# A change to a kernel

A Trainium2 kernel in Tile for eight cores. Each change is traced through the code before it is run; then its result is given, and at the end why.

## The inputs

From the reference program:

~~~python
kernel_name = 'mk_xattn_seq_d1_seqx_r2_40f633'
~~~

The reference program's inputs, by name, type and shape, before any split over the cores:

~~~text
x: bfloat16 [2, 2048, 640]
ctx_2048: bfloat16 [2, 154, 1024]
fside_S_0: bfloat16 [2048]
L0_xattn_W_q: bfloat16 [640, 640]
L0_xattn_W_k: bfloat16 [1024, 640]
L0_xattn_W_v: bfloat16 [1024, 640]
L0_xattn_W_k_ip: bfloat16 [1024, 640]
L0_xattn_W_v_ip: bfloat16 [1024, 640]
L0_xattn_W_out: bfloat16 [640, 640]
L0_xattn_b_out: bfloat16 [640]
~~~

## The kernel

This version passes the check below.

~~~python
from concourse import mybir
import concourse.bass as bass
from concourse.libnrt import PhysicalAddress, get_dma_mask_from_physical, logical_to_physical_core_id
F32 = mybir.dt.float32
BF = mybir.dt.bfloat16
AF = mybir.ActivationFunctionType
ALU = mybir.AluOpType
AX = mybir.AxisListType
ET = mybir.EngineType
EPS2 = 1e-24
LNS = 2.0 ** 20
SCALE = 32 ** -0.5
ZMIN, ZMAX = 1e-6, 1e15
RNMAX = (EPS2 * LNS) ** -0.5
GROUPS = [list(range(8))]
QUARTER = ("core_b", "hbm")
def input_shard_spec():
    return {
        "x": ("core_a", QUARTER, None),
        "ctx_2048": ("core_a", None, None),
        "fside_S_0": (QUARTER,),
        "L0_xattn_W_k": (None, QUARTER),
        "L0_xattn_W_v": (None, QUARTER),
        "L0_xattn_W_k_ip": (None, QUARTER),
        "L0_xattn_W_v_ip": (None, QUARTER),
    }
def _phys(arm, rank):
    base = arm.logical - arm.logical % 8
    return logical_to_physical_core_id(base + rank, arm.node_id_4, trn_type="TRN2")
def kernel(tc, ins, outs):
    nc = tc.nc
    out = outs[0]
    x = ins["x"].rearrange("b s c -> (b s) c").rearrange("(p k) c -> p k c", k=4)
    ctx = ins["ctx_2048"].rearrange("b t e -> (b t) e")
    out_t = out.rearrange("b s c -> (b s) c").rearrange("(r p k) c -> p r k c", p=128, k=4)
    with (
        tc.sbuf_pool(name="const", bufs=1) as cp,
        tc.sbuf_pool(name="work", bufs=2) as wp,
        tc.sbuf_pool(name="prod", bufs=8) as ep,
        tc.sbuf_pool(name="exact", bufs=1) as fp,
        tc.psum_pool(name="psc", bufs=2) as psc,
        tc.psum_pool(name="pgm", bufs=2) as pgm,
        tc.psum_pool(name="pgl", bufs=1) as pgl,
        tc.psum_pool(name="pvz", bufs=1) as pvz,
        tc.psum_pool(name="pmi", bufs=1) as pmi,
        tc.manual_schedule(engines={ET.PE, ET.Activation, ET.DVE, ET.Pool, ET.SP}),
    ):
        def ct(shape, dt, name):
            return cp.tile(shape, dt, name=name)
        V, A, T, P = nc.vector, nc.scalar, nc.tensor, nc.gpsimd
        ctxm = ct([128, 1024], BF, "ctxm")
        ctxl = ct([26, 1024], BF, "ctxl")
        wk, wv, wki, wvi = (ct([128, 8, 160], BF, n) for n in ("wk", "wv", "wki", "wvi"))
        wq = ct([128, 5, 640], BF, "wq")
        wout = ct([128, 5, 640], BF, "wout")
        xs = ct([128, 4, 640], BF, "xs")
        mask = ct([128, 4], BF, "mask")
        nc.sync.dma_start(out=ctxm[:], in_=ctx[0:128, :])
        nc.scalar.dma_start(out=ctxl[:], in_=ctx[128:154, :])
        for t, n in ((wk, "L0_xattn_W_k"), (wv, "L0_xattn_W_v"), (wki, "L0_xattn_W_k_ip"), (wvi, "L0_xattn_W_v_ip")):
            nc.sync.dma_start(out=t[:], in_=ins[n].rearrange("(p k) c -> p k c", k=8))
        nc.sync.dma_start(out=xs[:], in_=x)
        nc.sync.dma_start(out=wq[:], in_=ins["L0_xattn_W_q"].rearrange("(p k) c -> p k c", k=5))
        nc.sync.dma_start(out=mask[:], in_=ins["fside_S_0"].rearrange("(p k) -> p k", k=4))
        warm = ct([128, 512], BF, "warm")
        V.memset(warm[:], 0.0)
        ident = ct([128, 128], BF, "ident")
        P.memset(ident[:], 0.0)
        P.affine_select(out=ident[:], in_=ident[:], compare_op=ALU.not_equal, fill=1.0,
                        base=0, pattern=[[-1, 128]], channel_multiplier=1)
        ones = ct([128, 1], BF, "ones")
        kbd = ct([128, 5, 128], BF, "kbd")
        kip = ct([128, 5, 16], BF, "kip")
        vipt = ct([128, 480], BF, "vipt")
        gbd = ct([128, 128], BF, "gbd")
        bdv = ct([128, 5, 148], BF, "bdv")
        g2ml = ct([128, 32], BF, "g2ml")
        bdone = ct([128, 4], BF, "bdone")
        vmm = ct([128, 20, 37], BF, "vmm")
        V.memset(ones[:], 1.0)
        for t in (kbd, kip, vipt, gbd, g2ml, bdone):
            V.memset(t[:], 0.0)
        zsel = ct([128, 4], BF, "zsel")
        V.tensor_copy(zsel[:], ident[:, 22:128:32])
        for j in range(4):
            V.memset(bdone[32 * j:32 * j + 22, j:j + 1], 1.0)
            V.memset(gbd[32 * j:32 * j + 22, 32 * j + 22:32 * j + 23], 1.0)
        V.memset(g2ml[:, 22:23], 1.0)
        P.memset(bdv[:], 0.0)
        P.memset(vmm[:, :, 36:37], 1.0)
        for j in range(4):
            P.memset(bdv[32 * j:32 * j + 22, :, 37 * j + 36:37 * j + 37], 1.0)
        A.preload_act_table_set("natural_log_exp_and_others")
        pw = psc.tile([128, 512], F32, name="sc")
        for _ in range(8):
            T.matmul(pw[:], lhsT=warm[:, 0:128], rhs=warm[:], start=True, stop=True)
        junk = ct([26, 1024], BF, "junk")
        ssq = ct([26, 1], F32, "ssq")
        A.activation(junk[:], ctxl[:], AF.Square, accum_out=ssq[:])
        V.tensor_scalar(ssq[:], ssq[:], EPS2, None, ALU.max)
        rip = ct([26, 1], F32, "rip")
        A.activation(rip[:], ssq[:], AF.Ln, scale=LNS)
        A.activation(rip[:], rip[:], AF.Exp, scale=-0.5)
        rsel = ct([26, 4], BF, "rsel")
        V.tensor_scalar(rsel[:], ident[0:26, 22:26], rip[:], LNS ** 0.5, ALU.mult, ALU.mult)
        one26 = ct([26, 128], BF, "one26")
        V.memset(one26[:], 1.0)
        sel = ct([22, 4, 32], BF, "sel")
        V.memset(sel[:], 0.0)
        V.tensor_copy(sel[:, :, 0:22], ident[0:22, 0:22].unsqueeze(1).to_broadcast([22, 4, 22]))
        ctxT = ct([128, 8, 154], BF, "ctxT")
        for hf in range(4):
            pt = (psc if hf % 2 else pgm).tile([128, 2, 154], BF, name="sc" if hf % 2 else "gm")
            for k2 in range(2):
                k = hf * 2 + k2
                T.transpose(pt[:, k2, 0:128], ctxm[:, k::8], ident[:])
                T.transpose(pt[:, k2, 128:154], ctxl[:, k::8], ident[0:26, 0:26])
            (A.copy if hf % 2 else V.tensor_copy)(ctxT[:, 2 * hf:2 * hf + 2, :], pt[:])
        kA = ct([128, 158], BF, "kA")
        kB = ct([32, 158], BF, "kB")
        vms = ct([128, 160], BF, "vms")
        vls = ct([22, 160], BF, "vls")
        pk = pvz.tile([128, 158], F32, name="vza")
        pk5 = pvz.tile([32, 158], F32, name="vzb")
        for dst, c0, c1 in ((pk, 0, 128), (pk5, 128, 160)):
            for k in range(8):
                T.matmul(dst[:, 0:150], lhsT=wk[:, k, c0:c1], rhs=ctxT[:, k, 0:150], start=k == 0, stop=k == 7)
        pv = psc.tile([128, 160], F32, name="sc")
        pvl = psc.tile([22, 160], F32, name="sc")
        for k in range(8):
            T.matmul(pv[:], lhsT=ctxT[:, k, 0:128], rhs=wv[:, k, :], start=k == 0, stop=k == 7)
        A.copy(vms[:], pv[:])
        for k in range(8):
            T.matmul(pvl[:], lhsT=ctxT[:, k, 128:150], rhs=wv[:, k, :], start=k == 0, stop=k == 7)
        V.tensor_copy(vls[:], pvl[:])
        for w, lo in ((wki, 150), (wvi, 154)):
            for dst, c0, c1 in ((pk, 0, 128), (pk5, 128, 160)):
                for k in range(8):
                    T.matmul(dst[:, lo:lo + 4], lhsT=w[:, k, c0:c1], rhs=ctxT[:, k, 150:154], start=k == 0, stop=k == 7)
        V.tensor_copy(kA[:], pk[:])
        A.copy(kB[:], pk5[:])
        kT = ct([128, 5, 158], BF, "kT")
        vm4 = ct([128, 640], BF, "vm4")
        vl4 = ct([22, 640], BF, "vl4")
        recv = [ct([128, 8, 640], BF, f"recv{i}") for i in range(4)]
        mine = [ct([128, 640], BF, f"mine{i}") for i in range(4)]
        with tc.collective(replica_groups=GROUPS, shared_outs=[kT[:], vm4[:], vl4[:], *[r[:] for r in recv]], sems=6) as cc:
            for arm in tc.SwitchCoreId([ET.Pool]):
                r = arm.logical % 8
                b, q = r // 4, r % 4
                me = _phys(arm, r)
                taken = 0
                transfers = []
                for q2 in range(4):
                    to = _phys(arm, b * 4 + q2)
                    pa = PhysicalAddress.from_phys(to, node_id=arm.node_id_4)
                    free = get_dma_mask_from_physical(me, to) & ~taken
                    es = [e for e in range(16) if free >> e & 1][:4]
                    assert len(es) == 4
                    m = sum(1 << e for e in es)
                    taken |= m
                    def D(ap):
                        return bass.Dst(ap, rid=pa.rid, pnc=pa.pnc, write_sem=cc.sems[4].sem)
                    pieces = [([vms[:]], [D(vm4[:, 160 * q:160 * q + 160])]),
                              ([vls[:]], [D(vl4[:, 160 * q:160 * q + 160])])]
                    for n in range(5):
                        g, j = divmod(5 * q + n, 4)
                        src = kA[32 * n:32 * n + 32, :] if n < 4 else kB[:]
                        pieces.append(([src], [D(kT[32 * j:32 * j + 32, g, :])]))
                    transfers.append(bass.RemoteDMATransfer(dma_engine_mask=m, pieces=pieces))
                cc.remote_dma_fused(transfers)
            P.memset(wout[0:1, 0, 0:1], 0.0)
            nc.sync.dma_start(out=wout[:], in_=ins["L0_xattn_W_out"].rearrange("(g p) c -> p g c", g=5))
            us = ct([81, 640], BF, "us")
            nc.sync.dma_start(out=us[80:81, :], in_=ins["L0_xattn_b_out"][:].unsqueeze(0))
            cc.wait_inc(cc.sems[4], 16, acquire=[kT[:], vm4[:], vl4[:]])
            xT = ct([128, 5, 512], BF, "xT")
            def xtr(k):
                pool, name = ((psc, "sc"), (psc, "sc"), (pvz, "vza"), (pvz, "vzb"), (psc, "sc"))[k]
                pt = pool.tile([128, 512], BF, name=name)
                for st in range(4):
                    T.transpose(pt[:, st * 128:(st + 1) * 128], xs[:, st, k::5], ident[:])
                (V.tensor_copy if k % 2 == 0 else A.copy)(xT[:, k, :], pt[:])
            xtr(0)
            pgx = pgm.tile([22, 26], F32, name="gm")
            for k in range(8):
                T.matmul(pgx[:], lhsT=ctxT[:, k, 128:150], rhs=ctxT[:, k, 128:154], start=k == 0, stop=k == 7)
            gls = ct([22, 26], BF, "gls")
            V.tensor_copy(gls[:], pgx[:])
            xtr(1)
            prip = pmi.tile([128, 4], F32, name="mi")
            T.matmul(prip[:], lhsT=one26[:], rhs=rsel[:], start=True, stop=True)
            ripb = ct([128, 4], F32, "ripb")
            V.tensor_copy(ripb[:], prip[:])
            xtr(2)
            xtr(3)
            pr = pgl.tile([128, 26], F32, name="gl")
            T.matmul(pr[:], lhsT=sel[:].rearrange("p a b -> p (a b)"), rhs=gls[:], start=True, stop=True)
            xtr(4)
            qT = ct([128, 5, 512], BF, "qT")
            def qproj(g):
                pq = (pgm if g == 0 else pmi).tile([128, 512], F32, name="gm" if g == 0 else "mi")
                for k in range(5):
                    T.matmul(pq[:], lhsT=wq[:, k, 128 * g:128 * g + 128], rhs=xT[:, k, :], start=k == 0, stop=k == 4)
                V.tensor_copy(qT[:, g, :], pq[:])
            for j in range(4):
                R = slice(32 * j, 32 * j + 32)
                V.tensor_copy(kbd[R, :, 32 * j:32 * j + 22], kT[R, :, 128:150])
            qproj(0)
            for j in range(4):
                R = slice(32 * j, 32 * j + 32)
                V.tensor_copy(gbd[R, 32 * j:32 * j + 22], pr[R, 0:22])
            gmm = ct([128, 128], BF, "gmm")
            def gram():
                pg = pgm.tile([128, 154], F32, name="gm")
                for k in range(8):
                    T.matmul(pg[:], lhsT=ctxT[:, k, 0:128], rhs=ctxT[:, k, 0:154], start=k == 0, stop=k == 7)
                V.tensor_scalar(g2ml[:, 0:22], pg[:, 128:150], 2.0, None, ALU.mult)
                V.tensor_copy(gmm[:], pg[:, 0:128])
                V.tensor_tensor(vmm[:, :, 32:36], pg[:, 150:154].unsqueeze(1).to_broadcast([128, 20, 4]), ripb[:].unsqueeze(1).to_broadcast([128, 20, 4]), ALU.mult)
                for j in range(4):
                    R = slice(32 * j, 32 * j + 32)
                    V.tensor_tensor(bdv[R, :, 37 * j + 32:37 * j + 36], pr[R, 22:26].unsqueeze(1).to_broadcast([32, 5, 4]), ripb[R].unsqueeze(1).to_broadcast([32, 5, 4]), ALU.mult)
            P.tensor_copy(vmm[:, :, 0:32], vm4[:].rearrange("p (h d) -> p h d", d=32))
            vlv = vl4[:].rearrange("p (g j d) -> p g j d", j=4, d=32)
            for j in range(4):
                R = slice(32 * j, 32 * j + 32)
                P.tensor_copy(bdv[32 * j:32 * j + 22, :, 37 * j:37 * j + 32], vlv[:, :, j, :])
            for j in range(4):
                R = slice(32 * j, 32 * j + 32)
                P.tensor_copy(kip[R, :, 4 * j:4 * j + 4], kT[R, :, 150:154])
            for j in range(4):
                R = slice(32 * j, 32 * j + 32)
                P.tensor_copy(vipt[R].rearrange("p (g c) -> p g c", c=96)[:, :, 4 * j:4 * j + 4], kT[R, :, 154:158])
            maskf = ct([128, 4], F32, "maskf")
            P.tensor_copy(maskf[:], mask[:])
            pipt = [ct([128, 81], BF, f"pip{n}") for n in range(2)]
            for t in pipt:
                P.memset(t[:, 80:81], 1.0)
            def build_us(hf):
                C = slice(320 * hf, 320 * hf + 320)
                pu = (psc if hf else pmi).tile([80, 320], F32, name="sc" if hf else "mi")
                for g in range(5):
                    T.matmul(pu[:], lhsT=vipt[:, 80 * g:80 * g + 80], rhs=wout[:, g, C], start=g == 0, stop=g == 4)
                V.tensor_copy(us[0:80, C], pu[:])
            em = [ct([128, 4, 512], BF, f"em{g}") for g in range(5)]
            eL = ct([128, 5, 512], BF, "eL")
            pL = ct([128, 5, 512], BF, "pL")
            pd0 = [ct([128, 4, 128], BF, f"pd0_{g}") for g in range(5)]
            rows = lambda i: slice(128 * i, 128 * i + 128)
            flat = lambda t: t.rearrange("p a b -> p (a b)")
            st_ = [dict() for _ in range(4)]
            def scores(g):
                ts = [pool.tile([128, 512], F32, name=name) for pool, name in ((psc, "sc"), (psc, "sc"), (pvz, "vza"), (pvz, "vzb"))]
                for j, t in enumerate(ts):
                    R = slice(32 * j, 32 * j + 32)
                    T.matmul(t[:], lhsT=kT[R, g, 0:128], rhs=qT[R, g, :], start=True, stop=True)
                for j, t in enumerate(ts):
                    A.activation(em[g][:, j, :], t[:], AF.Exp, scale=SCALE)
            def scores_left(g):
                t = pgm.tile([128, 512], F32, name="gm")
                T.matmul(t[:], lhsT=kbd[:, g, :], rhs=qT[:, g, :], start=True, stop=True)
                A.activation(eL[:, g, :], t[:], AF.Exp, scale=SCALE)
            def gram_left(g):
                gl = pgl.tile([128, 512], F32, name="gl")
                for j in range(4):
                    T.matmul(gl[32 * j:32 * j + 32, :], lhsT=g2ml[:], rhs=em[g][:, j, :], start=True, stop=False, skip_group_check=True)
                T.matmul(gl[:], lhsT=gbd[:], rhs=eL[:, g, :], start=False, stop=True, skip_group_check=True)
                V.tensor_tensor(pL[:, g, :], gl[:], eL[:, g, :], ALU.mult)
            def vz_of(i, g):
                S = st_[i]
                return (S["vza"], g) if g < 3 else (S["vzb"], g - 3)
            def gram_main(i, g, later=False):
                e = em[g][:, :, rows(i)]
                gm = pgm.tile([128, 4, 128], F32, name="gm")
                T.matmul(gm[:], lhsT=gmm[:], rhs=e, start=True, stop=True)
                st_[i]["pd", g] = pd = pd0[g] if i == 0 else ep.tile([128, 4, 128], BF, name="pd")
                if g in (0, 2):
                    gb = ep.tile([128, 4, 128], BF, name="gb")
                    A.copy(gb[:], gm[:])
                    P.tensor_tensor(pd[:], gb[:], e, ALU.mult)
                elif later:
                    return lambda: V.tensor_tensor(pd[:], gm[:], e, ALU.mult)
                else:
                    V.tensor_tensor(pd[:], gm[:], e, ALU.mult)
            def values(i, g):
                S = st_[i]
                if g == 0 and "vza" not in S:
                    S["vza"] = pvz.tile([128, 492], F32, name="vza")
                if g == 3 and "vzb" not in S:
                    S["vzb"] = pvz.tile([128, 428], F32, name="vzb")
                vz, gg = vz_of(i, g)
                ao = 444 if g < 3 else 296
                v = vz[:, 148 * gg:148 * gg + 148]
                T.matmul(v, lhsT=eL[:, g, rows(i)], rhs=bdv[:, g, :], start=gg == 0, stop=False, skip_group_check=True)
                for j in range(4):
                    T.matmul(v[:, 37 * j:37 * j + 37], lhsT=em[g][:, j, rows(i)], rhs=vmm[:, 4 * g + j, :], start=False, stop=True, skip_group_check=True)
                T.matmul(vz[:, ao + 16 * gg:ao + 16 * gg + 16], lhsT=qT[:, g, rows(i)], rhs=kip[:, g, :], start=False, stop=True, skip_group_check=True)
            def s_main(i, g):
                S = st_[i]
                if g == 0:
                    S["S"] = psc.tile([128, 20], F32, name="sc")
                pd = S["pd", g]
                for j in range(4):
                    c = 4 * g + j
                    T.matmul(S["S"][:, c:c + 1], lhsT=pd[:, j, :], rhs=ones[:], start=c == 0, stop=False, skip_group_check=True)
            def s_left(i):
                for g in range(5):
                    T.matmul(st_[i]["S"][:, 4 * g:4 * g + 4], lhsT=pL[:, g, rows(i)], rhs=bdone[:], start=False, stop=True, skip_group_check=True)
            okb = ct([128, 80], BF, "okb")
            def zsums(zs, g):
                for i in range(4):
                    c = 16 * g + 4 * i
                    T.matmul(zs[:, c:c + 4], lhsT=pL[:, g, rows(i)], rhs=zsel[:], start=c == 0, stop=True, skip_group_check=True)
            def zcheck(zs, c0, c1):
                zc = zs[:, c0:c1]
                ok = ct([128, c1 - c0], F32, f"ok{c0}")
                V.tensor_scalar(ok[:], zc, ZMIN, None, ALU.is_ge)
                V.scalar_tensor_tensor(okb[:, c0:c1], zc, ZMAX, ok[:], ALU.is_le, ALU.mult)
            def zcount():
                pc = pmi.tile([1, 80], F32, name="mi")
                T.matmul(pc[:], lhsT=ones[:], rhs=okb[:], start=True, stop=True)
                cnt = ct([1, 1], mybir.dt.int32, "cnt")
                with nc.allow_low_precision(reason="whole numbers up to 10240"):
                    V.tensor_reduce(cnt[:], pc[:], axis=AX.X, op=ALU.add)
                return cnt
            def exact(cnt):
                n_ok = nc.values_load(cnt[:], engines=(ET.PE, ET.Activation, ET.DVE, ET.Pool))
                with tc.If(n_ok < 10240, preferred_fallthrough_block=True):
                    for g in range(5):
                        t = psc.tile([128, 512], F32, name="sc")
                        T.matmul(t[:], lhsT=kbd[:, g, :], rhs=qT[:, g, :], start=True, stop=True)
                        low = fp.tile([128, 512], F32, name="low")
                        V.tensor_copy(low[:], t[:])
                        for j in range(4):
                            R, RL = slice(32 * j, 32 * j + 32), slice(32 * j, 32 * j + 22)
                            t = psc.tile([128, 512], F32, name="sc")
                            T.matmul(t[:], lhsT=kT[R, g, 0:128], rhs=qT[R, g, :], start=True, stop=True)
                            raw, mxa, lft, mxl = (fp.tile([128, 512], F32, name=n) for n in ("raw", "mxa", "lft", "mxl"))
                            V.tensor_copy(raw[:], t[:])
                            P.memset(lft[:], -3e38)
                            P.tensor_copy(lft[0:22], low[RL])
                            P.partition_all_reduce(mxl[:], lft[:], 128, bass.bass_isa.ReduceOp.max)
                            P.partition_all_reduce(mxa[:], raw[:], 128, bass.bass_isa.ReduceOp.max)
                            V.tensor_tensor(mxa[:], mxa[:], mxl[:], ALU.max)
                            V.tensor_tensor(raw[:], raw[:], mxa[:], ALU.subtract)
                            V.tensor_tensor(low[RL], low[RL], mxa[RL], ALU.subtract)
                            A.activation(em[g][:, j, :], raw[:], AF.Exp, scale=SCALE)
                        A.activation(eL[:, g, :], low[:], AF.Exp, scale=SCALE)
                        gram_left(g)
                        gram_main(0, g)
                        values(0, g)
                    run(norm(0, 0), norm(0, 1))
            def state(i):
                S = st_[i]
                for n, sh, dt in (("zr", [128, 20], F32), ("zr2", [128, 20], F32), ("sn", [128, 20, 4], F32), ("rn", [128, 20], F32),
                                  ("at", [128, 20, 32], BF), ("asb", [128, 20, 4], F32)):
                    S[n] = wp.tile(sh, dt, name=n)
            def norm(i, part):
                S = st_[i]
                vz, h0, nh = (S["vzb"], 12, 8) if part else (S["vza"], 0, 12)
                H = slice(h0, h0 + nh)
                t = vz[:, 0:37 * nh].rearrange("p (h c) -> p h c", c=37)
                zr = S["zr"]
                def over_z(dst, src, w):
                    V.tensor_tensor(dst, src, zr[:, H].unsqueeze(2).to_broadcast([128, nh, w]), ALU.mult)
                return [lambda: V.reciprocal(zr[:, H], t[:, :, 36]),
                        lambda: V.tensor_copy(S["asb"][:, H, :], vz[:, 37 * nh:41 * nh].rearrange("p (h n) -> p h n", n=4)),
                        lambda: V.tensor_tensor(S["zr2"][:, H], zr[:, H], zr[:, H], ALU.mult),
                        lambda: over_z(S["sn"][:, H, :], t[:, :, 32:36], 4),
                        lambda: over_z(S["at"][:, H, :], t[:, :, 0:32], 32)]
            def norms(i):
                rn = st_[i]["rn"]
                V.scalar_tensor_tensor(rn[:], st_[i]["S"][:], 1e-30, st_[i]["zr2"][:], ALU.max, ALU.mult)
                A.activation(rn[:], rn[:], AF.Ln, scale=LNS)
                A.activation(rn[:], rn[:], AF.Exp, scale=-0.5)
            def fuse(i):
                S = st_[i]
                f = wp.tile([128, 20, 4], F32, name="f")
                mx = wp.tile([128, 20], F32, name="mx")
                S["pe"] = pe = wp.tile([128, 20, 4], F32, name="pe")
                def last():
                    V.tensor_tensor(f[:], f[:], mx[:].unsqueeze(2).to_broadcast([128, 20, 4]), ALU.subtract)
                    A.activation(pe[:], f[:], AF.Exp, scale=0.5 * LNS ** 0.5)
                return [lambda: V.scalar_tensor_tensor(f[:], S["rn"][:].unsqueeze(2).to_broadcast([128, 20, 4]), RNMAX, S["sn"][:], ALU.min, ALU.mult),
                        lambda: V.scalar_tensor_tensor(f[:], S["asb"][:], 2.0 * SCALE * LNS ** -0.5, f[:], ALU.mult, ALU.add),
                        lambda: V.tensor_reduce(mx[:], f[:], axis=AX.X, op=ALU.max),
                        last]
            def ip_probs(i):
                S = st_[i]
                sm = wp.tile([128, 20], F32, name="sm")
                pip = pipt[i % 2][:, 0:80].rearrange("p (h n) -> p h n", n=4)
                return [lambda: V.tensor_reduce(sm[:], S["pe"][:], axis=AX.X, op=ALU.add),
                        lambda: V.reciprocal(sm[:], sm[:]),
                        lambda: V.scalar_tensor_tensor(pip, S["pe"][:], maskf[:, i:i + 1], sm[:].unsqueeze(2).to_broadcast([128, 20, 4]), ALU.mult, ALU.mult)]
            def run(*lists):
                for k in range(max(map(len, lists))):
                    for ops in lists:
                        if k < len(ops):
                            ops[k]()
            def tr_at(i):
                S = st_[i]
                pt = psc.tile([128, 5, 128], BF, name="sc")
                atf = flat(S["at"][:])
                for g in range(5):
                    T.transpose(pt[:, g, :], atf[:, 128 * g:128 * g + 128], ident[:])
                S["aT"] = aT = wp.tile([128, 5, 128], BF, name="aT")
                A.copy(aT[:], pt[:])
            def tr_ip(i):
                S = st_[i]
                pt = psc.tile([81, 128], BF, name="sc")
                T.transpose(pt[:], pipt[i % 2][:], ident[:])
                S["pT"] = pT = wp.tile([81, 128], BF, name="pT")
                A.copy(pT[:], pt[:])
            def residual(i, hf):
                S = st_[i]
                if i == 3:
                    po = pvz.tile([128, 320], F32, name="vzb" if hf else "vza")
                else:
                    po = (pgl if hf else pmi).tile([128, 320], F32, name="gl" if hf else "mi")
                S["po", hf] = po
                if i > 1:
                    T.matmul(po[:], lhsT=ident[:], rhs=xs[:, i, 320 * hf:320 * hf + 320], start=True, stop=False)
            def outproj(i, hf):
                S = st_[i]
                for g in range(5):
                    T.matmul(S["po", hf][:], lhsT=S["aT"][:, g, :], rhs=wout[:, g, 320 * hf:320 * hf + 320], start=i < 2 and g == 0, stop=False)
            def outproj_ip(i, hf):
                S = st_[i]
                C = slice(320 * hf, 320 * hf + 320)
                po = S["po", hf]
                T.matmul(po[:], lhsT=S["pT"][:], rhs=us[:, C], start=False, stop=True)
                if i > 1:
                    (V.tensor_copy if hf or i == 2 else A.copy)(mine[i][:, C], po[:])
                else:
                    tmp = wp.tile([128, 320], F32, name="tmp")
                    A.copy(tmp[:], po[:])
                    P.tensor_tensor(mine[i][:, C], tmp[:], xs[:, i, C], ALU.add)
            def send(i, parts=((0, 640),)):
                for arm in tc.SwitchCoreId([ET.Pool, ET.SP]):
                    r = arm.logical % 8
                    root = _phys(arm, 0)
                    masks = [get_dma_mask_from_physical(_phys(arm, q), root) for q in range(8)]
                    arrivals = sum(bin(m).count("1") for m in masks[1:])
                    for n, (c0, c1) in enumerate(parts):
                        C = slice(c0, c1)
                        if r == 0:
                            nc.sync.dma_start(out=out_t[:, 0, i, C], in_=mine[i][:, C])
                        else:
                            pa = PhysicalAddress.from_phys(root, node_id=arm.node_id_4)
                            cc.remote_dma(recv[i][:, r, C], mine[i][:, C], remote_sem=cc.sems[i + 2 * n], pid=pa.pnc,
                                          routing_id=pa.rid, dma_engine_mask=masks[r])
                    if r == 0:
                        for n, (c0, c1) in enumerate(parts):
                            C = slice(c0, c1)
                            cc.wait_inc(cc.sems[i + 2 * n], arrivals, acquire=[recv[i][:, :, C]])
                            nc.sync.dma_start(out=out_t[:, 1:8, i, C], in_=recv[i][:, 1:8, C])
            def keep_busy(n):
                pw = psc.tile([128, 512], F32, name="sc")
                for _ in range(n):
                    T.matmul(pw[:], lhsT=warm[:, 0:128], rhs=warm[:], start=True, stop=True)
            qproj(1)
            for g in range(5):
                scores(g)
                scores_left(g)
                if g:
                    gram_left(g - 1)
                else:
                    gram()
                if g < 3:
                    qproj(g + 2)
                elif g == 3:
                    build_us(0)
            build_us(1)
            state(0)
            gram_left(4)
            gram_main(0, 0)
            values(0, 0)
            zs = psc.tile([128, 80], F32, name="sc")
            for g in range(5):
                zsums(zs, g)
            zcheck(zs, 0, 80)
            gram_main(0, 1)
            values(0, 1)
            cnt = zcount()
            gram_main(0, 2)
            values(0, 2)
            gram_main(0, 3)
            values(0, 3)
            gram_main(0, 4)
            values(0, 4)
            exact(cnt)
            run(norm(0, 0))
            run(norm(0, 1))
            gram_main(1, 0)
            for g in range(4):
                s_main(0, g)
            values(1, 0)
            values(1, 1)
            for i in range(1, 4):
                p = i - 1
                state(i)
                s_main(p, 4)
                s_left(p)
                norms(p)
                gram_main(i, 1)
                values(i, 2)
                tr_at(p)
                gram_main(i, 2)
                run(fuse(p), norm(i, 0)[:4])
                gram_main(i, 3)
                values(i, 3)
                residual(p, 0)
                outproj(p, 0)
                run(ip_probs(p), norm(i, 0)[4:])
                gram_main(i, 4)
                values(i, 4)
                residual(p, 1)
                outproj(p, 1)
                s_main(i, 0)
                s_main(i, 1)
                if i < 3:
                    values(i + 1, 0)
                tr_ip(p)
                if i < 3:
                    gram_main(i + 1, 0)
                    values(i + 1, 1)
                s_main(i, 2)
                s_main(i, 3)
                run(norm(i, 1))
                if i < 3:
                    outproj_ip(p, 0)
                    outproj_ip(p, 1)
                    send(p)
            s_main(3, 4)
            s_left(3)
            norms(3)
            outproj_ip(2, 0)
            outproj_ip(2, 1)
            send(2)
            tr_at(3)
            residual(3, 0)
            residual(3, 1)
            outproj(3, 0)
            outproj(3, 1)
            run(fuse(3))
            run(ip_probs(3))
            tr_ip(3)
            outproj_ip(3, 0)
            outproj_ip(3, 1)
            send(3, ((0, 320), (320, 640)))
~~~

## The check

Each version is built for the chip and then run in the instruction-level simulator with its race detector on. The run must end, and the outputs must be finite and agree with the reference within bounds. A version can fail by a data race, a semaphore race, a deadlock, NaN or inf, wrong values, a read of memory that it has not written, or a refusal by the build. The simulator fills memory that was never written with NaN and refuses most reads of bytes that still belong to an earlier tile. Tile gives a tile its slot at its first write; tiles of one tag take their slots in the order in which the code first writes them, while other ready work may be reordered; a deadlock over slots is found when the kernel is built.

## Change 1, to the kernel above

~~~diff
--- before.py
+++ after.py
@@ -60,7 +60,9 @@
         for t, n in ((wk, "L0_xattn_W_k"), (wv, "L0_xattn_W_v"), (wki, "L0_xattn_W_k_ip"), (wvi, "L0_xattn_W_v_ip")):
             nc.sync.dma_start(out=t[:], in_=ins[n].rearrange("(p k) c -> p k c", k=8))
         nc.sync.dma_start(out=xs[:], in_=x)
-        nc.sync.dma_start(out=wq[:], in_=ins["L0_xattn_W_q"].rearrange("(p k) c -> p k c", k=5))
+        wq_t = ins["L0_xattn_W_q"].rearrange("(p k) c -> p k c", k=5)
+        nc.sync.dma_start(out=wq[:, :, 0:256], in_=wq_t[:, :, 0:256])
+        nc.sync.dma_start(out=wq[:, :, 256:640], in_=wq_t[:, :, 256:640])
         nc.sync.dma_start(out=mask[:], in_=ins["fside_S_0"].rearrange("(p k) -> p k", k=4))
         warm = ct([128, 512], BF, "warm")
         V.memset(warm[:], 0.0)
@@ -121,24 +123,29 @@
         vms = ct([128, 160], BF, "vms")
         vls = ct([22, 160], BF, "vls")
         pk = pvz.tile([128, 158], F32, name="vza")
-        pk5 = pvz.tile([32, 158], F32, name="vzb")
-        for dst, c0, c1 in ((pk, 0, 128), (pk5, 128, 160)):
-            for k in range(8):
-                T.matmul(dst[:, 0:150], lhsT=wk[:, k, c0:c1], rhs=ctxT[:, k, 0:150], start=k == 0, stop=k == 7)
+        for k in range(8):
+            T.matmul(pk[:, 0:150], lhsT=wk[:, k, 0:128], rhs=ctxT[:, k, 0:150], start=k == 0, stop=k == 7)
         pv = psc.tile([128, 160], F32, name="sc")
-        pvl = psc.tile([22, 160], F32, name="sc")
         for k in range(8):
             T.matmul(pv[:], lhsT=ctxT[:, k, 0:128], rhs=wv[:, k, :], start=k == 0, stop=k == 7)
         A.copy(vms[:], pv[:])
+        p4 = pvz.tile([128, 160], F32, name="vzb")
         for k in range(8):
-            T.matmul(pvl[:], lhsT=ctxT[:, k, 128:150], rhs=wv[:, k, :], start=k == 0, stop=k == 7)
-        V.tensor_copy(vls[:], pvl[:])
-        for w, lo in ((wki, 150), (wvi, 154)):
-            for dst, c0, c1 in ((pk, 0, 128), (pk5, 128, 160)):
-                for k in range(8):
-                    T.matmul(dst[:, lo:lo + 4], lhsT=w[:, k, c0:c1], rhs=ctxT[:, k, 150:154], start=k == 0, stop=k == 7)
+            for c0, w, lhsT, rhs in ((0, 22, ctxT[:, k, 128:150], wv[:, k, :]), (32, 4, ctxT[:, k, 150:154], wvi[:, k, :]),
+                                     (64, 4, ctxT[:, k, 150:154], wki[:, k, :]), (96, 32, wk[:, k, 128:160], ctxT[:, k, 0:150])):
+                T.matmul(p4[c0:c0 + w, 0:rhs.shape[-1]], lhsT=lhsT, rhs=rhs, start=k == 0, stop=k == 7, skip_group_check=True,
+                         tile_position=(0, c0))
+        ipn = ct([68, 160], BF, "ipn")
+        V.tensor_copy(ipn[64:68, :], p4[64:68, :])
+        V.tensor_copy(ipn[32:36, :], p4[32:36, :])
+        V.tensor_copy(vls[:], p4[0:22, :])
+        V.tensor_copy(kB[:, 0:150], p4[96:128, 0:150])
+        pi = pgl.tile([32, 8], F32, name="gl")
+        for c0, lo in ((64, 0), (32, 4)):
+            for dst, a0, a1 in ((pk[:, 150 + lo:154 + lo], 0, 128), (pi[:, lo:lo + 4], 128, 160)):
+                T.matmul(dst, lhsT=ipn[c0:c0 + 4, a0:a1], rhs=ident[c0:c0 + 4, c0:c0 + 4], start=True, stop=True, skip_group_check=True)
         V.tensor_copy(kA[:], pk[:])
-        A.copy(kB[:], pk5[:])
+        V.tensor_copy(kB[:, 150:158], pi[:])
         kT = ct([128, 5, 158], BF, "kT")
         vm4 = ct([128, 640], BF, "vm4")
         vl4 = ct([22, 640], BF, "vl4")
@@ -474,20 +481,20 @@
             build_us(1)
             state(0)
             gram_left(4)
+            gram_main(0, 1)
             gram_main(0, 0)
             values(0, 0)
             zs = psc.tile([128, 80], F32, name="sc")
             for g in range(5):
                 zsums(zs, g)
             zcheck(zs, 0, 80)
-            gram_main(0, 1)
+            gram_main(0, 3)
             values(0, 1)
             cnt = zcount()
+            gram_main(0, 4)
+            values(0, 2)
             gram_main(0, 2)
-            values(0, 2)
-            gram_main(0, 3)
             values(0, 3)
-            gram_main(0, 4)
             values(0, 4)
             exact(cnt)
             run(norm(0, 0))
~~~

### Trace

**Step 1. Hunks in the diff's order.**
- The `wq` load becomes two DMAs on `nc.sync`, columns 0:256 and 256:640.
- `pk5` (tag `vzb`) and `pvl` (tag `sc`) go. `pk` keeps tag `vza`, with only `wk[:, k, 0:128]` in columns 0:150.
- A new `p4` [128,160] F32 takes tag `vzb`. Four products go to partitions 0, 32, 64 and 96 with `tile_position=(0, c0)`.
- A new SBUF tile `ipn` [68,160] BF is written at partitions 64:68 and 32:36. `vls` and `kB[:, 0:150]` are copied from `p4`.
- A new `pi` [32,8] F32 takes tag `gl`. Four K=4 matmuls against pieces of `ident` fill `pk[:, 150:158]` and `pi`. `kB[:, 150:158]` comes from `pi`.
- The `gram_main(0, ·)` order becomes 1, 0, 3, 4, 2, interleaved with `values` 0 to 4.

**Step 2. The wq split.** Columns 0:256 and 256:640 cover 640 with no overlap. `qproj(g)` reads `wq[:, k, 128*g:128*g+128]`: g=0 and g=1 lie in the first piece, while g=2, 3 and 4 lie in the second. Each read depends on its own piece, and source and destination shapes agree. Closed.

**Step 3. Do the four groups in `p4` clear one another's bits?** At k=0 all four matmuls have `start=True`. Their outputs are 0:22, 32:36, 64:68 and 96:128, one quadrant each. The Trainium skill's PSUM page gives the cleared region as the bank times the quadrants written, so group 96 starting after group 0 leaves quadrant 0 alone. At k=1 the matmuls add, at k=4 likewise, and k=7 ends them. All four use 128 rows at row position 0 and differ in column tile, which that page allows in one bank on disjoint partitions. Widths are 160, 160, 160 and 150, so one row of 640 bytes fits a bank.

**Step 4. What is read from `p4` and `ipn`?** The reads `p4[64:68, :]`, `p4[32:36, :]`, `p4[0:22, :]` and `p4[96:128, 0:150]` are exactly the written areas. `ipn` rows 0:32 and 36:64 are never written, but the matmuls read only `ipn[64:68]` and `ipn[32:36]`. VectorE has one PSUM input in each copy, and the outputs are in SBUF. No unwritten read is found.

**Step 5. Are the values right?** For c0=64, `p4[64+n, a]` is the sum of ctx[150+n] times `wki[:, a]`. The matmul gives sum over p of `ipn[64+p, a] * ident[64+p, 64+n]`, which is `ipn[64+n, a]`, in `pk[a, 150+n]`. For c0=32 it uses `wvi` and lands at 154+n. In `pi`, columns 0:4 are K and 4:8 are V, and they go to `kB[:, 150:158]`. The only rounding is to BF, as in the former copies, and an identity product keeps it. `start=True` on `pk[:, 150:154]` clears only bits over that bank; the finished data in 0:150 stays.

**Step 6. Which array rows do the K=4 matmuls use?** The row tile follows the start partition of the operands. In issue order:
1. `pk[:, 150:154]` from partitions 64:68, row tile 64.
2. `pi[:, 0:4]` from 64:68, row tile 64.
3. `pk[:, 154:158]` from 32:36, row tile 32.
4. `pi[:, 4:8]` from 32:36, row tile 32.

Numbers 1 and 3 write the one bank of `pk` on all four quadrants, from disjoint row tiles. Numbers 2 and 4 do the same in quadrant 0 of `pi`'s bank. Number 2 is followed by number 3, in another row tile and another bank, before number 4.

**Step 7. Does anything order 1 before 3, or 2 before 4?** All four are on TensorE, so only queue order is available. The Trainium skill's PSUM page says different row tiles cannot access one bank at the same time and that software must synchronize them. It measured error 1004 for this at four or more fp32 columns per matmul, and the width here is four. Program order of starts and completions does not stop overlap: the TensorE page shows different row tiles overlapping, with starts about 4 ns apart.

Could the wait on `ipn` help? Number 3 needs `V.tensor_copy(ipn[32:36, :], ...)`. That copy waits on `p4`, not on number 1, so its completion says nothing about number 1's write. Could Tile add a wait? Its bank tracking serializes pairs of two different engines; two TensorE instructions get queue order only, and row tiles are the named exception. `skip_group_check=True` adds no wait. Nothing printed closes this.

**Step 8. Does the passing code have the same pair?** In `scores`, the row tiles of `kT[R, g, ...]` go to four separate tiles `ts[j]`, each in its own bank. The transposes of `ctxl` use 26 rows from partition 0, which share rows with their 128-row neighbours. `outproj_ip` uses 81 rows from 0. No other bank takes writes from disjoint row tiles without a wait between.

**Step 9. Slots.** `vzb`: `p4` is released by its four VectorE copies before `xtr(3)`. `vza`: `pk` is released by `kA`. `gl`: `pi` is released by the `kB` copy before `pr`. No copy waits on a later tile. `sc` has one tile fewer. `ipn` costs 320 bytes per partition.

**Step 10. The reordered `gram_main`.** The `gm` tiles come in order 1, 0, 3, 4, 2 over two slots. Tiles 3 and 4 take the slots freed by VectorE on 1 and `A.copy` on 0, in whichever order they come free, and tile 2 waits for VectorE on 3. VectorE does pd1, then `zcheck`, then pd3. `zcheck` waits on `zsums`, which TensorE issues before gram 3. No cycle appears. `values` keeps 0, 1, 2, 3, 4, so `start=gg == 0` comes first in each bank. All five `pd` exist before `s_main(0, g)`.

**Step 11. Weighing.** Values, slots, shapes and initialization all close. The open fault is the pair of TensorE writes from row tiles 64 and 32 into `pk`'s bank, met before the same pair in `pi`. It lies on every core's path ahead of any output. The one doubt is whether the intervening `pi` matmul spaces the writes far enough, or whether the detector orders TensorE against itself. The forecast is a PSUM bank conflict reported as a data race.

Verdict before the run: it fails with a data race (chance of passing: 36 in 100).

### Result

The version failed with a data race.

~~~text
concourse.bass_interp.WorkerRaceCondition: Worker process crashed during simulation: 1 (exit code 1), 2 (exit code 1), 3 (exit code 1), 4 (exit code 1), 5 (exit code 1), 6 (exit code 1), 7 (exit code 1), 8 (exit code 1)
Worker 1 raised bass_rust.PsumBankConflict: PSUM bank conflict (core 0): PE WRITE(vza_236) and the earlier PE WRITE(vza_236) both use PSUM bank 5, partitions 0-31, and nothing orders them: the earlier instruction is PE instruction #146 and engine PE is only synchronized with PE instructions through #144. PSUM collision: two Tensor Engine matmuls from different row tiles (stationary operands at SBUF partitions 64 and 32, tiling mode 32x128) write the same PSUM bank quadrant (partitions 0-127 and 0-127) without ordering. The PE array runs different row tiles of one tiling mode concurrently; on t [cut]
Prior Instruction I-294 :  PE Matmult out=[dt.float32@vza_236_set+150:[[158, 128], [1, 4]]] in=[dt.bfloat16@ident_145_set+8256:[[128, 4], [1, 4]], dt.bfloat16@ipn_288_set+10240:[[160, 4], [1, 128]]] start_tensor_calc=True stop_tensor_calc=True tile_size=(32, 128) tile_position=(64, 0) ldweights=False  layer=timed_kernel
Current Instruction I-296 :  PE Matmult out=[dt.float32@vza_236_set+154:[[158, 128], [1, 4]]] in=[dt.bfloat16@ident_145_set+4128:[[128, 4], [1, 4]], dt.bfloat16@ipn_288_set+5120:[[160, 4], [1, 128]]] start_tensor_calc=True stop_tensor_calc=True tile_size=(32, 128) tile_position=(32, 0) ldweights=False  update:S[PE_88]+=3 layer=timed_kernel
Prior Instruction Traceback:
File "kernel.py", line 146, in kernel
T.matmul(dst, lhsT=ipn[c0:c0 + 4, a0:a1], rhs=ident[c0:c0 + 4, c0:c0 + 4], start=True, stop=True, skip_group_check=True)
~~~

## Trying a fix

Steps 6 and 7 found it: I-294, number 1, and I-296, number 3, write `pk` (`vza_236`, bank 5) from row tiles 64 and 32. `pi` has the same pair. Both halves of `ipn` need one row tile. The message is cut after "concurrently; on t".

~~~diff
--- before.py
+++ after.py
@@ -136,13 +136,13 @@
                 T.matmul(p4[c0:c0 + w, 0:rhs.shape[-1]], lhsT=lhsT, rhs=rhs, start=k == 0, stop=k == 7, skip_group_check=True,
                          tile_position=(0, c0))
-        ipn = ct([68, 160], BF, "ipn")
-        V.tensor_copy(ipn[64:68, :], p4[64:68, :])
-        V.tensor_copy(ipn[32:36, :], p4[32:36, :])
+        ipn = ct([4, 2, 160], BF, "ipn")
+        V.tensor_copy(ipn[:, 0, :], p4[64:68, :])
+        V.tensor_copy(ipn[:, 1, :], p4[32:36, :])
         V.tensor_copy(vls[:], p4[0:22, :])
         V.tensor_copy(kB[:, 0:150], p4[96:128, 0:150])
         pi = pgl.tile([32, 8], F32, name="gl")
-        for c0, lo in ((64, 0), (32, 4)):
+        for n, lo in ((0, 0), (1, 4)):
             for dst, a0, a1 in ((pk[:, 150 + lo:154 + lo], 0, 128), (pi[:, lo:lo + 4], 128, 160)):
-                T.matmul(dst, lhsT=ipn[c0:c0 + 4, a0:a1], rhs=ident[c0:c0 + 4, c0:c0 + 4], start=True, stop=True, skip_group_check=True)
+                T.matmul(dst, lhsT=ipn[:, n, a0:a1], rhs=ident[0:4, 0:4], start=True, stop=True, skip_group_check=True)
         V.tensor_copy(kA[:], pk[:])
         V.tensor_copy(kB[:, 150:158], pi[:])
~~~

All four K=4 products now read partitions 0:4, so they share row tile 0 and queue order suffices in both banks. The copies shift partitions from 64 and 32 to 0, as `kB[:, 0:150]` already does from 96. Values stay the same, and `ipn` grows to 640 bytes per partition, which fits. The failing version was built, so its slots hold. A later fault, hidden by the early stop, is the remaining risk. Chance of passing: 88 in 100.

The patched version passed the check.

The run confirms that four K=4 products from partitions 0:4 pass; the patched version was not run on a chip. The patch cures the fault with no added wait, giving up 320 more bytes per partition for `ipn`. The try's "Both halves of `ipn` need one row tile" is too strong: separate banks or a wait would also do. The pair in `pi` was never run unpatched, and no hunk was tested alone.

## Why change 1 failed

The deciding rule is in the message and on the Trainium skill's PSUM page: different row tiles of one tiling mode may not write one bank quadrant without ordering. Disjoint columns of the bank do not help. Before the change, `wki` and `wvi` were multiplied over all 128 rows, so no two of those writes came from disjoint row tiles.

The page measured error 1004 for different row tiles of one tiling mode at four or more fp32 columns, the width here. This exact sequence, with a `pi` matmul between the two, was not run on a chip.

The trace in hindsight. Steps 6 and 7 decided it, and they hold: the wait for the copy into `ipn[32:36]` does not cover the first write.

The result settles step 11's doubt as far as the checker goes: it does not order TensorE against itself across row tiles, and the intervening matmul does not help. The second pair, in `pi`'s bank, is not named by the message. The patched version keeps both pairs of writes but issues them from one row tile. It also keeps the four column groups of `p4`, the `wq` split and the new `gram_main` order, which supports steps 2, 3 and 10 in the simulator only.

To carry over. When a change adds matmuls whose operands start at different 32-partition offsets, list the PSUM bank and quadrants each writes, and for any bank quadrant that different row tiles of one tiling mode write find a wait or an explicit drain that covers the earlier matmul, since TensorE queue order does not separate such row tiles.
